# A change to a kernel

A Trainium2 kernel in raw Bass for eight cores. Each change is traced through the code before it is run; then its result is given, and at the end why.

## The inputs

From the reference program:

~~~python
kernel_name = 'mk_conv_preact_d1_conv_nchw384_be76ce'
_drawn_inputs = setup_inputs
def setup_inputs(seed: int = 0):
    np.random.seed(seed)
    _w = jnp.asarray
    def _rec_inputs():
        import jax
        import jax.numpy as jnp
        _gk = jax.random.key(seed)
        x = -4.65e-05 + 0.9999 * jax.random.normal(jax.random.fold_in(_gk, 1), (2, 384, 256, 256), jnp.float32)
        return x
    x = _rec_inputs()
    def _L0_conv_setup():
        import jax, jax.numpy as jnp
        import numpy as np
        B, DIM, H, W = (2, 384, 256, 256)
        HID = DIM * 1
        P = 8
        key = jax.random.key(seed)
        k0, k1, k2, k3, k4 = jax.random.split(key, 5)
        x = jax.random.normal(k0, (B, DIM, H, W), jnp.float32)
        fft_filter = jax.random.normal(k1, (HID, P, P // 2 + 1), jnp.float32)
        w_in = jax.random.normal(k2, (HID, DIM), jnp.float32) * (1.0 / np.sqrt(DIM))
        w_dw = jax.random.normal(k3, (HID, 1, 3, 3), jnp.float32) * (1.0 / 3.0)
        w_out = jax.random.normal(k4, (DIM, HID // 2), jnp.float32) * (1.0 / np.sqrt(HID // 2))
        return {'x': x, 'fft_filter': fft_filter, 'w_in': w_in, 'w_dw': w_dw, 'w_out': w_out}
    _L0_conv_all = _L0_conv_setup()
    _L0_conv_in = {k: v for k, v in _L0_conv_all.items() if k in ('fft_filter', 'w_in', 'w_dw', 'w_out', )}
    del _L0_conv_all
    return {
        "x": x,
        "L0_conv_fft_filter": _L0_conv_in["fft_filter"],
        "L0_conv_w_in": _L0_conv_in["w_in"],
        "L0_conv_w_dw": _L0_conv_in["w_dw"],
        "L0_conv_w_out": _L0_conv_in["w_out"],
    }
def setup_inputs(seed=0):
    import zlib
    import numpy as np
    out = dict(_drawn_inputs(seed))
    spreads = {}
    factors = {}
    for name, (base, spread) in spreads.items():
        noise = np.random.default_rng([zlib.crc32(name.encode()), seed]).standard_normal(out[name].shape)
        drawn = base * np.exp(spread * noise) if base else spread * noise
        out[name] = jnp.asarray(drawn.astype(out[name].dtype))
    for name, factor in factors.items():
        out[name] = (out[name] * factor).astype(out[name].dtype)
    return out
~~~

## The kernel

This version passes the check below. Parts that the changes do not touch are left out, as marked.

~~~python
from contextlib import ExitStack
import concourse.bass as bass
from concourse import mybir
F32 = mybir.dt.float32
F32R = mybir.dt.float32r
ALU = mybir.AluOpType
ACT = mybir.ActivationFunctionType
P = 128
EDGE = 8
NB, CH, H, W = 2, 384, 256, 256
CORES = 8
SIDE = H // 2
KT = CH // P
# ... lines 14 to 16 left out
SR = 2 * EDGE
OWN = SIDE // SR
STRIPS = OWN + 1
TW = SIDE + 2
NPAIR = 4
PARTS = SIDE // (NPAIR * EDGE)
# ... lines 23 to 31 stand in the diff
F_BANKS, M_BANKS, O_BANKS = 3, 2, 3
EARLY = 16
BN = 512
CHUNK = 2048
# ... lines 36 to 39 left out
LO = HID2 - P
def has_more(g):
    return g % PARTS == PARTS - 1 or g == GROUPS_X - 1
def pairs_of(g):
    first = g // PARTS * STRIP_PAIRS + g % PARTS * NPAIR
    return range(first, first + NPAIR + has_more(g)) if g < GROUPS_X else range(0)
def part_of(n):
    S, q = n // STRIP_PAIRS, n % STRIP_PAIRS
    p = min(q // NPAIR, (1 if S == OWN else PARTS - 1))
    return S * PARTS + p, q - p * NPAIR
FIRST_COLS = 3 * PC // 2
WINDOWS = ([(0, 1, SR - 1, 0, FIRST_COLS), (0, 1, SR - 1, FIRST_COLS, SIDE - FIRST_COLS)]
           + [(S, 0, SR, 0, SIDE) for S in range(1, OWN - 1)]
           + [(OWN - 1, 0, SR // 2, 0, SIDE), (OWN - 1, SR // 2, SR // 2, 0, SIDE), (OWN, 0, 1, 0, SIDE)])
# ... lines 54 to 60 stand in the diff
    return WINDOWS[w][1]
def win_rows(w):
    return WINDOWS[w][2]
def area(w):
    _, r0, nr, c0, nc = WINDOWS[w]
    return slice(r0, r0 + nr), slice(c0, c0 + nc)
def chunks(w):
    _, r0, nr, _, cols = WINDOWS[w]
    per = 512 // cols
    return [(max(r, r0), min(r + per, r0 + nr)) for r in range(r0 // per * per, r0 + nr, per)]
def out_products(w, p):
# ... lines 72 to 79 stand in the diff
    def meet(v):
        return all(a.start < b.stop and b.start < a.stop for a, b in zip(area(v), area(w)))
    return max([v + 1 for v in range(w) if meet(v)], default=0)
# ... lines 83 to 96 stand in the diff
            for name in names:
                use[name] = n
# ... lines 99 to 107 stand in the diff
    return sum(len(dma_taps(tile, v)) for v in range(w))
def dma_order(w):
    return [(k, i) for k in (2, 1, 0) for i in range(len(dma_taps(k, w)))]
PRODUCTS = [(w, k, i) for w in range(NW) for k, i in dma_order(w)]
# ... lines 112 to 115 left out
def centers_before(tile, w):
    return w - (sum(v < w for v in TENSOR_WINDOWS) if tile == 1 else 0)
def taps_before(tile, w):
    return sum(vector_taps(tile, v) for v in range(w))
def conv_kernel(nc, x_all, x_px, x_own, w_in, w_out, w_dw, filt, dft, dft_t, select, group_mean, diag, out):
    with ExitStack() as ctx:
        def sb(name, shape, dt=F32):
            return ctx.enter_context(nc.sbuf_tensor(name, shape, dt))
        def sem(name):
# ... lines 125 to 132 stand in the diff
        g1_hi = sb("g1_hi", [P, SR, SIDE], F32R)
        g1_lo = sb("g1_lo", [P, SR, SIDE], F32R)
        g2 = sb("g2", [P, SR, SIDE], F32R)
        pool_s = sb("pool_s", [P, 2])
        tf = sb("tf", [P, TFRING, CH])
        wi_hi = sb("wi_hi", [P, KT, CH], F32R)
        wi_lo = sb("wi_lo", [P, KT, CH], F32R)
        wo1_hi = sb("wo1_hi", [P, CH], F32R)
        wo1_lo = sb("wo1_lo", [P, CH], F32R)
        wo2_hi = sb("wo2_hi", [P, CH], F32R)
        wo2_lo = sb("wo2_lo", [P, CH], F32R)
        minus_one = sb("minus_one", [P, P], F32R)
        fil = sb("fil", [P, CH])
        dft_s = sb("dft_s", [P, P])
        dftt_s = sb("dftt_s", [P, P])
        taps = sb("taps", [P, KT, 10])
        beta = sb("beta", [P, KT])
# ... lines 150 to 162 left out
        ps = ctx.enter_context(nc.psum_tensor("ps", [P, 8, 512], F32))
# ... lines 164 to 172 left out
        fil_ready = sem("fil_ready")
# ... lines 174 to 176 left out
        beta_ready = sem("beta_ready")
        zeroed = sem("zeroed")
        wo2_padded = sem("wo2_padded")
        xt_in = [sem(f"xt_in{r}") for r in range(XRING)]
        b_done = sem("b_done")
# ... lines 182 to 185 left out
        tf_ready = sem("tf_ready")
        d_done = sem("d_done")
        emptied = sem("emptied")
        halo_ready = sem("halo_ready")
        tmp_ready = sem("tmp_ready")
        tap_in = [sem(f"tap_in{k}") for k in range(KT)]
        pool_step = sem("pool_step")
        center_ready = [sem(f"center_ready{k}") for k in range(KT)]
        diag_made = sem("diag_made")
        summed = sem("summed")
        tap = [sem(f"tap{k}") for k in range(KT)]
        gelu_ready = sem("gelu_ready")
        g_ready = sem("g_ready")
        g1_ready = sem("g1_ready")
        g2_ready = sem("g2_ready")
        w_done = sem("w_done")
        res_in = [sem(f"res_in{m}") for m in range(KT)]
        stored = [sem(f"stored{m}") for m in range(KT)]
# ... lines 204 to 206 left out
        def wait(eng, s, value):
            if value > 0:
                eng.wait_ge(s, value)
        def t_whole(S):
            return USE["right", S] + 1
        def dw_ops(w, k):
            strip, r0, nr, c0, cols = WINDOWS[w]
            dst = acc[:, k, r0:r0 + nr, c0:c0 + cols]
            centers, by_dmas, others = [], [], []
            for di in (-1, 0, 1):
                for dj in (-1, 0, 1):
                    if k == 1 and w in TENSOR_WINDOWS:
                        continue
                    op = (dst, t_buf[:, strip % 2, k, r0 + 1 + di:r0 + 1 + di + nr, c0 + 1 + dj:c0 + 1 + dj + cols],
                          taps[:, k, (di + 1) * 3 + dj + 1:(di + 1) * 3 + dj + 2])
                    by_dma = (di, dj) in dma_taps(k, w)
# ... lines 223 to 229 stand in the diff
            rows, cols = area(w)
            if w == 0:
                return tmp[P - LO:P, 0, rows, cols]
# ... lines 233 to 252 stand in the diff
        def bank(use):
            return ps[:, F_BANKS + M_BANKS + use % O_BANKS]
# ... lines 255 to 258 left out
        def t_bank(S, p, k):
            cols = PC if S < OWN else 2 * PC
            rows = SR if S < OWN else 1
            return bank(USE["t", S, p, k])[:, 0:rows * cols].rearrange("p (r c) -> p r c", c=cols)
        block = ctx.enter_context(nc.Block())
        @block.sync
        def _(sp):
            for dst, src in ((wi[:], w_in.rearrange("(k p) o -> p k o", p=P)),
# ... lines 267 to 269 left out
                             (wo_raw[P - LO:P, 1], w_out[P:HID2]),
                             (diag_s, diag),
# ... lines 272 to 285 stand in the diff
                if w >= NW - 2:
                    sp.wait_ge(emptied, USE["y", w, m, len(chunks(w)) - 1] + 1)
                elif w == NW - 3:
                    sp.wait_ge(late_res_in[m], 16)
                else:
# ... lines 291 to 306 stand in the diff
                                 x_all[n // NCHUNK, n % NCHUNK]).then_inc(chunk_in[n % RING], 16)
                    continue
                for i in range(CHUNK // BN):
# ... lines 310 to 326 stand in the diff
            sp.wait_ge(late_stored, 3 * KT * 16)
        @block.gpsimd
        def _(pool):
            nc.gpsimd.memset(wo2_lo[0:P - LO].bitcast(F32), 0.0).then_inc(wo2_padded, 1)
            pool.wait_ge(stat_ready, KT)
            nc.gpsimd.memset(t_buf[:, :, :, :, 0:1], 0.0).then_inc(zeroed, 1)
            nc.gpsimd.memset(t_buf[:, 0, :, 1, 1:TW], 0.0).then_inc(zeroed, 1)
            nc.gpsimd.memset(pool_s[:], 0.0).then_inc(pool_step, 1)
            def add_x(w, m):
                if not 0 <= w < NW - 2:
                    return
                pool.wait_ge(emptied, USE["y", w, m, len(chunks(w)) - 1] + 1)
                pool.dma_start(y_of(w, m), own(x_own, w, m), accum_op=ALU.add
                               ).then_inc(res_in[m] if w < NW - 3 else late_res_in[m], 16)
            def add_tap(w, n):
                if w >= NW or n >= len(dma_order(w)):
                    return
# ... lines 344 to 366 stand in the diff
            pe.wait_ge(set_in, 176)
            nc.tensor.matmul(ps[:, 7, 0:CH], sel_s, filt_s, start=True, stop=True).then_inc(filter_made, 1)
            def group_sum(n, bank):
# ... lines 370 to 372 left out
            def mean_share(bank):
                pe.wait_ge(gs, 13)
                for k in range(KT):
                    for c in range(KT):
                        mm = nc.tensor.matmul(ps[:, bank, k:k + 1], wi[:, c, k * P:(k + 1) * P], gst[:, 11:12],
                                              start=(c == 0), stop=(c == KT - 1))
                mm.then_inc(gp, 1)
# ... lines 380 to 392 stand in the diff
                if n >= PAIRS:
                    return
# ... lines 395 to 399 left out
            def mix(n):
                pe.wait_ge(lo_ready, n + 1)
                wait(pe, tf_ready, n - M_BANKS + 1)
                for k in range(KT):
# ... lines 404 to 409 left out
                    mm = nc.tensor.matmul(mix_bank(n), lo, wi_hi[:, k], start=False, stop=(k == KT - 1))
                mm.then_inc(a_done, 1)
            def through_mixing(n):
# ... lines 413 to 472 stand in the diff
                pe.wait_ge(halo_ready, win_strip(w) * KT)
                for n, (r0, r1) in enumerate(chunks(w)):
                    use = USE["taps", w, n]
                    wait(pe, emptied, use - O_BANKS + 1)
                    o = bank(use).rearrange("p (r c) -> p r c", c=SIDE)
                    for tap in range(9):
                        di, dj = tap // 3, tap % 3
                        mm = nc.tensor.matmul(o, tap_diag(tap),
                                              t_buf[:, win_strip(w) % 2, 1, r0 + di:r1 + di, dj:dj + SIDE],
                                              start=(tap == 0), stop=(tap == 8))
                    mm.then_inc(summed, 1)
# ... lines 484 to 492 left out
            pe.wait_ge(wo_split, 4)
            pe.wait_ge(wo2_padded, 1)
# ... lines 495 to 508 stand in the diff
        def _(act):
            def evacuate_forward(n):
                if n >= PAIRS:
                    return
                act.wait_ge(b_done, n + 1)
                wait(act, a_done, n - BXRING + 1)
                nc.scalar.activation(bx_hi[:, n % BXRING], dft_bank(n), ACT.Identity).then_inc(bx_ready, 1)
            def evacuate_rest(n):
# ... lines 517 to 519 left out
                nc.scalar.activation(bx_lo[:, n % BXRING], dft_bank(n), ACT.Identity).then_inc(lo_ready, 1)
            def buffer_free(S, k):
                if S >= 2:
                    w = S - 1
# ... lines 524 to 564 stand in the diff
                act.wait_ge(emptied, t_whole(S - 1))
                buffer_free(S, k)
# ... lines 567 to 573 stand in the diff
            def evacuate_taps(w, n):
                act.wait_ge(summed, TENSOR_WINDOWS.index(w) * len(chunks(w)) + n + 1)
                if n == 0:
                    act.wait_ge(g1_ready, there_before(w) * 2)
                r0, r1 = chunks(w)[n]
                nc.scalar.activation(acc[:, 1, r0:r1], bank(USE["taps", w, n]).rearrange("p (r c) -> p r c", c=SIDE),
                                     ACT.Copy, scale=-1.0).then_inc(emptied, 1)
            def center(w, k, h):
                if not 0 <= w < NW:
                    return
                if h == 0:
                    act.wait_ge(emptied, t_there(w))
# ... lines 586 to 593 left out
            def product(w, n, h):
                if n >= len(dma_order(w)):
                    return
                k, i = dma_order(w)[n]
                use = PRODUCTS.index((w, k, i))
                if h == 0 and use >= TMPS:
                    w_was, k_was, i_was = PRODUCTS[use - TMPS]
                    act.wait_ge(tap_in[k_was], (dma_taps_before(k_was, w_was) + i_was + 1) * 16)
                _, src, weight = dw_ops(w, k)[1][i]
                rows = half_rows(w, h)
                ins = nc.scalar.activation(tmp_rows(w, use)[:, rows], src[:, rows], ACT.Copy, scale=weight)
                if h == 1:
                    ins.then_inc(tmp_ready, 1)
            def gelu(w, k, h):
# ... lines 608 to 615 stand in the diff
                dst = src if k == 0 else gelu2(w)
                rows = half_rows(w, h)
                if rows.stop > rows.start:
# ... lines 619 to 621 left out
            def leading_part(w, k, h):
                if not 0 <= w < NW:
                    return
                if h == 0:
                    act.wait_ge(g_ready, w * 2 + (2 if k == 1 else 1))
                    wait(act, w_done, products_before(there_before(w)))
# ... lines 628 to 644 left out
            act.wait_ge(beta_ready, 1)
            for S in range(NW + 1):
                w = S
                def halves(task, *which):
                    return [lambda h=h: task(*which, h) for h in range(2)]
                def whole(task, *which):
                    return [lambda: task(*which)]
                l1, l2 = halves(leading_part, w - 1, 1), halves(leading_part, w, 2)
                c1, c2 = halves(center, w, 1), halves(center, w, 2)
# ... lines 654 to 659 stand in the diff
                    between = (
                        MOST * ([],),
                        ([], [], c2[:1], c2[1:], []),
                        (c1[:1], c1[1:], [], [], []),
                        ([], [], g2nd[:1], g2nd[1:], []),
                    )
                elif w == NW:
# ... lines 667 to 681 stand in the diff
                    )
                elif w == NW - 1:
                    between = (
                        MOST * ([],),
                        MOST * ([],),
# ... lines 687 to 699 stand in the diff
                    for i in range(MOST):
                        if i < len(pairs):
                            evacuate_forward(pairs[i] + AHEAD)
                        for task in between[p][i]:
# ... lines 704 to 713 stand in the diff
            nc.vector.tensor_copy(minus_one[:], diag_s).then_inc(diag_ready, 1)
            for k, hi in enumerate((wo1_hi, wo2_hi)):
                nc.vector.tensor_copy(hi[:], wo_raw[:, k]).then_inc(wo_split, 1)
            dve.wait_ge(wo_split, 2)
            for k, (hi, lo) in enumerate(((wo1_hi, wo1_lo), (wo2_hi, wo2_lo))):
                rows = slice(P - LO if k else 0, P)
# ... lines 720 to 722 left out
            nc.vector.tensor_copy(fil[:], ps[:, 7, 0:CH]).then_inc(fil_ready, 1)
# ... lines 724 to 769 left out
            def filtered(n):
                dve.wait_ge(a_done, n + 1)
                if n >= TFRING:
                    g = part_of(n - TFRING)[0]
                    dve.wait_ge(d_done, (g + 1) * KT + g // PARTS + has_more(g))
                nc.vector.tensor_tensor(tf[:, n % TFRING], mix_bank(n), fil[:], ALU.mult).then_inc(tf_ready, 1)
            def window(w):
                def first(op):
                    dst, src, weight = op
                    dve.wait_ge(emptied, t_there(w))
                    wait(dve, halo_ready, win_strip(w) * KT)
                    wait(dve, g_ready, there_before(w) * 2)
                    nc.vector.tensor_scalar(dst, src, weight, None, ALU.mult).then_inc(tap[0], 1)
# ... lines 783 to 792 stand in the diff
                    second = 2 if w in TENSOR_WINDOWS else 0
                    dve.wait_ge(gelu_ready, w * 2 + (2 if k == second else 1))
                    if k == 0:
                        if w in TENSOR_WINDOWS:
                            dve.wait_ge(emptied, USE["taps", w, len(chunks(w)) - 1] + 1)
                        else:
                            dve.wait_ge(tap[1], taps_before(1, w + 1))
                        a = acc[:, 1, *area(w)]
                        nc.vector.tensor_tensor(a, a, acc[:, 0, *area(w)], ALU.mult).then_inc(g_ready, 1)
                    else:
                        a = acc[P - LO:P, 2, *area(w)]
                        nc.vector.tensor_tensor(a, a, gelu2(w), ALU.mult).then_inc(g_ready, 1)
                todo = []
                for k in range(KT):
                    centers, _, others = dw_ops(w, k)
                    steps = [lambda o=centers[0]: first(o)] if k == 0 else []
                    n0 = len(steps)
# ... lines 810 to 815 stand in the diff
                c = c[2:]
                ops += c[:-3]
# ... lines 818 to 821 left out
            def rest_of_g(w, k):
                dve.wait_ge(g1_ready if k == 1 else g2_ready, w * 2 + 1)
                wait(dve, w_done, products_before(there_before(w)))
                if k == 1:
                    nc.vector.tensor_tensor(g1_lo[:, *area(w)], acc[:, 1, *area(w)],
                                            g1_hi[:, *area(w)].bitcast(F32), ALU.subtract).then_inc(g1_ready, 1)
# ... lines 828 to 845 left out
            for S in range(NW + 1):
# ... lines 847 to 859 left out
                elif w == NW - 1:
                    ops = last_taps[6:7] + rests[:1] + last_taps[7:9] + rests[1:]
                    left = last_taps[9:] + last_products
                    count = KT * len(chunks(w - 1))
                    for i in range(count):
                        ops += left[len(left) * i // count:len(left) * (i + 1) // count]
                        ops += [lambda w=w, i=i: plus_x(w - 1, i)]
                elif w == NW:
# ... lines 868 to 874 stand in the diff
                    late = ops.pop()
                at = 0
                for p in range(PARTS):
                    pairs = pairs_of(S * PARTS + p + 1)
# ... lines 879 to 884 stand in the diff
                        at = until
                        if i < len(pairs):
                            filtered(pairs[i])
def _constants(np):
    rows = np.arange(EDGE)
# ... lines 890 to 919 left out
def kernel(x, L0_conv_fft_filter, L0_conv_w_in, L0_conv_w_dw, L0_conv_w_out):
# ... lines 921 to 932 left out
    for b in range(NB):
        image = np.ascontiguousarray(x[b][inner].reshape(KT, P, NCHUNK, CHUNK).transpose(0, 2, 1, 3))
        for c in range(CORES // NB):
            turn = slice(None, None, -1 if c // 2 else 1), slice(None, None, -1 if c % 2 else 1)
            mine = x[b][(slice(None), *turn)]
            taps = w_dw[order][:, 0][(slice(None), *turn)]
            filt = fft[order][:, reverse] if c // 2 != c % 2 else fft[order]
# ... lines 940 to 946 stand in the diff
                    if S < OWN:
# ... lines 948 to 957 stand in the diff
                **shared,
# ... lines 959 to 975 left out
~~~

## The check

Each version is built for the chip and then run in the instruction-level simulator with its race detector on. The run must end, and the outputs must be finite and agree with the reference within bounds. A version can fail by a data race, a semaphore race, a deadlock, NaN or inf, wrong values, a read of memory that it has not written, or a refusal by the build. The simulator fills memory that was never written with NaN and refuses most reads of bytes that still belong to an earlier tile.

## Change 1, to the kernel above

~~~diff
--- before.py
+++ after.py
@@ -23,9 +23,11 @@
 GROUPS_X = OWN * PARTS + 2
 PC = NPAIR * EDGE
 MOST = NPAIR + 1
-XRING = 3
+UNIT = 2
+XRING = 6
 STRIP_PAIRS = PARTS * NPAIR + 1
 PAIRS = OWN * STRIP_PAIRS + 2 * NPAIR + 1
+UNITS = -(-PAIRS // UNIT)
 AHEAD = 3
 BXRING = AHEAD + 2
 TFRING = 2 * NPAIR + 1
@@ -54,7 +56,8 @@
 NW = len(WINDOWS)
 TENSOR_WINDOWS = (NW - 3, NW - 2)
 SUMMED_AFTER = {(NW - 3, 1): NW - 3, (NW - 3, PARTS - 1): NW - 2}
-PRODUCT_LATER = {0: 1, NW - 3: 5}
+PRODUCT_LATER = {0: 1, **{w: 4 for w in range(2, NW - 3)}, NW - 3: 5}
+OUT_FROM = {1: 0, 2: 2, 3: 6}
 def win_strip(w):
     return WINDOWS[w][0]
 def win_first(w):
@@ -72,8 +75,10 @@
     if not 0 <= w < NW:
         return []
     every = [(m, n) for m in range(KT) for n in range(len(chunks(w)))]
-    per = -(-len(every) // (PARTS - 1))
-    return every[per * (p - 1):per * p] if p else []
+    if p == 0:
+        return []
+    first, last = (len(every) * OUT_FROM.get(v, 12) // 12 for v in (p, p + 1))
+    return every[first:last]
 def products_before(w, p=0):
     return sum(KT * len(chunks(v)) for v in range(w)) + sum(len(out_products(w, v)) for v in range(p))
 def there_before(w):
@@ -83,14 +88,40 @@
 def half_rows(w, h):
     mid = win_rows(w) // 2
     return slice(0, mid) if h == 0 else slice(mid, win_rows(w))
+def bank_jobs(S, p):
+    g = S * PARTS + p
+    inverses = [("t", S, p, k) for k in range(KT)] if g < GROUPS_X else []
+    inverses += [("right", S)] if g < GROUPS_X and has_more(g) else []
+    outs = [("y", S - 1, m, c) for m, c in out_products(S - 1, p)]
+    slots = [[] for _ in range(MOST)]
+    if len(pairs_of(g + 1)) < NPAIR:
+        slots[0] = inverses + outs
+        return slots
+    last = len(pairs_of(g + 1)) - 1
+    for i, name in enumerate(inverses):
+        slots[min(i, 2)].append(name)
+    for i, name in enumerate(outs):
+        slots[max(0, last - (len(outs) - 1 - i))].append(name)
+    return slots
+COLUMNS = {"t": 4 * 3, "right": 5, "y": 20}
+PAIR_COLUMNS = 40
+def tensor_share(S, p, i):
+    work, until = 0, 0
+    for v in range(PARTS):
+        pairs = pairs_of(S * PARTS + v + 1)
+        for n in range(len(pairs)):
+            work += PAIR_COLUMNS
+            if (v, n) == (p, i):
+                until = work
+            work += sum(COLUMNS[job[0]] for job in bank_jobs(S, v)[n])
+        if (v, len(pairs)) == (p, i):
+            until = work
+    return until / work
 def _bank_uses():
     use, n = {}, 0
     for S in range(NW + 1):
         for p in range(PARTS):
-            g = S * PARTS + p
-            names = [("t", S, p, k) for k in range(KT)] if g < GROUPS_X else []
-            names += [("right", S)] if g < GROUPS_X and has_more(g) else []
-            names += [("y", S - 1, m, c) for m, c in out_products(S - 1, p)]
+            names = sum(bank_jobs(S, p), [])
             if (S, p) in SUMMED_AFTER:
                 w = SUMMED_AFTER[S, p]
                 names += [("taps", w, c) for c in range(len(chunks(w)))]
@@ -99,9 +130,8 @@
                 n += 1
     return use
 USE = _bank_uses()
-DMA_TAPS = (((0, 1), (0, -1)), ((0, 1), (0, -1)), ((0, 1),))
+DMA_TAPS = (((0, 1), (0, -1)), (), ((0, 1), (0, -1)))
 TMPS = 2
-TAPS_SLOT = (GROUPS_X - 3) % XRING
 def dma_taps(tile, w):
     return DMA_TAPS[tile] if 2 <= w < NW - 3 else ()
 def dma_taps_before(tile, w):
@@ -125,8 +155,8 @@
             return ctx.enter_context(nc.semaphore(name))
         t_buf = sb("t_buf", [P, 2, KT, SR + 2, TW])
         acc = sb("acc", [P, KT, SR, SIDE])
-        y = sb("y", [P, 2, SR, SIDE])
-        xt = sb("xt", [P, XRING, MOST, CH])
+        y = sb("y", [P, KT, SR, SIDE])
+        xt = sb("xt", [P, XRING, UNIT, CH])
         bx_hi = sb("bx_hi", [P, BXRING, CH], F32R)
         bx_lo = sb("bx_lo", [P, BXRING, CH], F32R)
         tmp = sb("tmp", [P, TMPS, SR, SIDE])
@@ -223,7 +253,7 @@
                     (centers if (di, dj) == (0, 0) else by_dmas if by_dma else others).append(op)
             return centers, by_dmas, others
         def tap_diag(tap):
-            return xt[:, TAPS_SLOT].rearrange("p q c -> p (q c)")[:, tap * P:(tap + 1) * P]
+            return xt[:].rearrange("p u q c -> p (u q c)")[:, tap * P:(tap + 1) * P]
         def tmp_rows(w, use):
             return tmp[:, use % TMPS, area(w)[0]]
         def gelu2(w):
@@ -233,20 +263,10 @@
             return t_buf[P - LO:P, win_strip(w) % 2, 2, rows, 1 + cols.start:1 + cols.stop]
         def t_there(w):
             return USE["t", 0, 1, KT - 1] + 1 if w == 0 else t_whole(win_strip(w))
-        y_last = xt[:, (GROUPS_X - 2) % XRING, 0].rearrange("p (m c) -> p m c", m=KT)
+        y_last = xt[:, XRING - 1, UNIT - 1].rearrange("p (m c) -> p m c", m=KT)
         def y_of(w, m):
             rows, cols = area(w)
-            if w == NW - 1:
-                return y_last[:, m:m + 1]
-            if w >= NW - 4 and m == KT - 1:
-                return tmp[:, 0 if w == NW - 4 else 1, rows]
-            return y[:, (w + m) % 2, rows, cols]
-        def y_stored_before(w, m):
-            if w >= NW - 4 and m == KT - 1:
-                return 0, 0
-            if w > NW - 4:
-                return (w + m + NW - 4) % 2, NW - 3
-            return (0, w + 1) if m == KT - 1 else (m + 1, w)
+            return y_last[:, m:m + 1] if w == NW - 1 else y[:, m, rows, cols]
         def own(x, w, m):
             first, cols = win_strip(w) * SR - 1 + win_first(w), area(w)[1]
             return x[m, :, first:first + win_rows(w), cols]
@@ -272,14 +292,14 @@
                              (dft_s[:], dft), (dftt_s[:], dft_t), (sel_s, select), (filt_s, filt),
                              (taps[:], w_dw.rearrange("(k p) o -> p k o", p=P))):
                 sp.dma_start(dst, src).then_inc(set_in, 16)
-            def load(g):
-                if g >= GROUPS_X:
-                    return
-                if g >= XRING:
-                    sp.wait_ge(b_done, pairs_of(g - XRING)[-1] + 1)
-                pairs = NPAIR + has_more(g)
-                sp.dma_start(xt[:, g % XRING, 0:pairs].rearrange("p q c -> p (q c)"), x_px[g, :, 0:pairs * CH]
-                             ).then_inc(xt_in[g % XRING], 16)
+            def load(u):
+                if u >= UNITS:
+                    return
+                if u >= XRING:
+                    sp.wait_ge(b_done, (u - XRING + 1) * UNIT)
+                pairs = min(UNIT, PAIRS - u * UNIT)
+                sp.dma_start(xt[:, u % XRING, 0:pairs].rearrange("p q c -> p (q c)"), x_px[u, :, 0:pairs * CH]
+                             ).then_inc(xt_in[u % XRING], 16)
             def store(w, m):
                 if not 0 <= w < NW:
                     return
@@ -291,16 +311,16 @@
                     sp.wait_ge(res_in[m], (w + 1) * 16)
                 sp.dma_start(own(out, w, m), y_of(w, m)).then_inc(stored[m] if w < NW - 3 else late_stored, 16)
             def load_late_x():
-                for m in range(KT - 1):
+                for m in range(KT):
                     sp.wait_ge(stored[m], (NW - 3) * 16)
-                sp.wait_ge(g_ready, (NW - 3) * 2)
                 sp.wait_ge(b_done, PAIRS)
                 for w in (NW - 2, NW - 1):
                     for m in range(KT):
                         sp.dma_start(y_of(w, m), own(x_own, w, m)).then_inc(late_x_in, 16)
             for n in range(KT * NCHUNK):
                 if n == KT * NCHUNK - EARLY:
-                    load(0)
+                    for u in range(2):
+                        load(u)
                 wait(sp, chunk_used, n - RING + 1)
                 if n < IN_PIECES:
                     sp.dma_start(ring[:, n % RING],
@@ -310,17 +330,22 @@
                     piece = slice(i * BN, (i + 1) * BN)
                     sp.dma_start(ring[:, n % RING, piece], x_all[n // NCHUNK, n % NCHUNK, :, piece]
                                  ).then_inc(piece_in[n - IN_PIECES][i], 16)
-            for g in range(1, XRING):
-                load(g)
+            for u in range(2, XRING):
+                load(u)
+            u = XRING
             for S in range(NW + 1):
                 for p in range(PARTS):
-                    load(S * PARTS + p + XRING)
-                    if p == 0:
-                        store(S - 2, 2)
-                        if S == NW - 2:
+                    pairs = pairs_of(S * PARTS + p + 1)
+                    while u < UNITS and pairs and (u - XRING + 1) * UNIT <= pairs[-1] + 1 + AHEAD:
+                        load(u)
+                        u += 1
+                    if p < 2:
+                        store(S - 2, p + 1)
+                        if (S, p) == (NW - 2, 1):
                             load_late_x()
-                    elif p >= 2:
-                        store(S - 1, p - 2)
+                    elif p == 2:
+                        store(S - 1, 0)
+            store(NW - 1, 1)
             store(NW - 1, 2)
             for m in range(KT):
                 sp.wait_ge(stored[m], (NW - 3) * 16)
@@ -344,23 +369,20 @@
                 k, i = dma_order(w)[n]
                 if i:
                     pool.wait_ge(tap_in[k], (dma_taps_before(k, w) + i) * 16)
-                elif k:
-                    pool.wait_ge(center_ready[k], centers_before(k, w + 1))
                 else:
-                    pool.wait_ge(tap[0], taps_before(0, w + 1))
+                    pool.wait_ge(tap[k], taps_before(k, w + 1))
                 use = PRODUCTS.index((w, k, i))
                 pool.wait_ge(pool_step, use + 1)
                 pool.wait_ge(tmp_ready, use + 1)
                 nc.gpsimd.tensor_tensor(pool_s[:, 1:2], pool_s[:, 0:1], pool_s[:, 0:1], ALU.add).then_inc(pool_step, 1)
                 pool.dma_start(dw_ops(w, k)[1][i][0], tmp_rows(w, use), accum_op=ALU.add).then_inc(tap_in[k], 16)
             for S in range(NW + 1):
-                last = sum(len(t) for t in DMA_TAPS) - 1
-                for n in range(last):
-                    add_tap(S, n)
-                    if n == last // 2:
-                        add_x(S - 1, 0)
+                add_tap(S, 0)
+                add_tap(S, 1)
+                add_x(S - 1, 0)
+                add_tap(S, 2)
+                add_tap(S, 3)
                 add_x(S - 1, 1)
-                add_tap(S, last)
                 add_x(S - 1, 2)
         @block.tensor
         def _(pe):
@@ -380,13 +402,13 @@
             def forward(n):
                 if n >= PAIRS:
                     return
-                g, q = part_of(n)
+                u, q = divmod(n, UNIT)
                 if q == 0:
-                    pe.wait_ge(xt_in[g % XRING], (g // XRING + 1) * 16)
+                    pe.wait_ge(xt_in[u % XRING], (u // XRING + 1) * 16)
                 wait(pe, lo_ready, n - F_BANKS + 1)
                 for k in range(KT):
                     mm = nc.tensor.matmul(dft_bank(n)[:, k * P:(k + 1) * P],
-                                          xt[:, g % XRING, q, k * P:(k + 1) * P], dft_s[:],
+                                          xt[:, u % XRING, q, k * P:(k + 1) * P], dft_s[:],
                                           start=(k == 0), stop=(k == KT - 1))
                 mm.then_inc(b_done, 1)
             def rest(n):
@@ -413,60 +435,58 @@
                 forward(n + AHEAD)
                 mix(n)
                 rest(n + AHEAD - 1)
-            def inverse(S, p):
+            by_patch = dftt_s[:].rearrange("f (a r c) -> f a r c", a=2, c=EDGE)
+            def inverse(S, p, k):
                 g = S * PARTS + p
-                if g >= GROUPS_X:
-                    return
                 pairs = pairs_of(g)
-                pe.wait_ge(tf_ready, pairs[-1] + 1)
-                if g == 0:
-                    pe.wait_ge(beta_ready, 1)
-                    pe.wait_ge(fil_ready, 1)
-                below = S == OWN
-                by_patch = dftt_s[:].rearrange("f (a r c) -> f a r c", a=2, c=EDGE)
+                if k == 0:
+                    pe.wait_ge(tf_ready, pairs[-1] + 1)
+                    if g == 0:
+                        pe.wait_ge(beta_ready, 1)
+                        pe.wait_ge(fil_ready, 1)
+                use = USE["t", S, p, k]
+                wait(pe, emptied, use - O_BANKS + 1)
+                for q in range(NPAIR):
+                    o = t_bank(S, p, k)
+                    if S == OWN:
+                        o = o[:, 0, q * 2 * EDGE:(q + 1) * 2 * EDGE].rearrange("p (a c) -> p a c", a=2)
+                        px = by_patch[:, :, 0]
+                    else:
+                        o = o[:, :, q * EDGE:(q + 1) * EDGE]
+                        px = dftt_s[:]
+                    mm = nc.tensor.matmul(o, tf[:, pairs[q] % TFRING, k * P:(k + 1) * P], px,
+                                          start=True, stop=True)
+                mm.then_inc(d_done, 1)
+            def inverse_right(S):
+                use = USE["right", S]
+                pairs = pairs_of(min((S + 1) * PARTS, GROUPS_X) - 1)
+                wait(pe, emptied, use - O_BANKS + 1)
+                px = (by_patch[:, 0, 0, 0:2] if S == OWN
+                      else dftt_s[:].rearrange("f (r c) -> f r c", c=EDGE)[:, :, 0])
                 for k in range(KT):
-                    use = USE["t", S, p, k]
-                    wait(pe, emptied, use - O_BANKS + 1)
-                    for q in range(NPAIR):
-                        o = t_bank(S, p, k)
-                        if below:
-                            o = o[:, 0, q * 2 * EDGE:(q + 1) * 2 * EDGE].rearrange("p (a c) -> p a c", a=2)
-                            px = by_patch[:, :, 0]
-                        else:
-                            o = o[:, :, q * EDGE:(q + 1) * EDGE]
-                            px = dftt_s[:]
-                        mm = nc.tensor.matmul(o, tf[:, pairs[q] % TFRING, k * P:(k + 1) * P], px,
-                                              start=True, stop=True)
-                    mm.then_inc(d_done, 1)
-                if has_more(g):
-                    use = USE["right", S]
-                    wait(pe, emptied, use - O_BANKS + 1)
-                    px = by_patch[:, 0, 0, 0:2] if below else dftt_s[:].rearrange("f (r c) -> f r c", c=EDGE)[:, :, 0]
-                    for k in range(KT):
-                        mm = nc.tensor.matmul(bank(use)[:, k * SR:k * SR + px.shape[1]],
-                                              tf[:, pairs[NPAIR] % TFRING, k * P:(k + 1) * P], px,
-                                              start=True, stop=True)
-                    mm.then_inc(d_done, 1)
-            def outward(S, p):
-                w = S - 1
-                todo = out_products(w, p)
-                if todo and todo[0] == (0, 0):
+                    mm = nc.tensor.matmul(bank(use)[:, k * SR:k * SR + px.shape[1]],
+                                          tf[:, pairs[NPAIR] % TFRING, k * P:(k + 1) * P], px,
+                                          start=True, stop=True)
+                mm.then_inc(d_done, 1)
+            def outward(w, m, n):
+                if (m, n) == (0, 0):
                     pe.wait_ge(g1_ready, (w + 1) * 2)
                     pe.wait_ge(g2_ready, (w + 1) * 2)
-                for m, n in todo:
-                    use = USE["y", w, m, n]
-                    wait(pe, emptied, use - O_BANKS + 1)
-                    r0, r1 = chunks(w)[n]
-                    cols = area(w)[1]
-                    c = cols.stop - cols.start
-                    o = bank(use)[:, 0:(r1 - r0) * c].rearrange("p (r c) -> p r c", c=c)
-                    mw = slice(m * P, (m + 1) * P)
-                    nc.tensor.matmul(o, wo1_hi[:, mw], g1_hi[:, r0:r1, cols], start=True, stop=False)
-                    nc.tensor.matmul(o, wo1_lo[:, mw], g1_hi[:, r0:r1, cols], start=False, stop=False)
-                    nc.tensor.matmul(o, wo1_hi[:, mw], g1_lo[:, r0:r1, cols], start=False, stop=False)
-                    nc.tensor.matmul(o, wo2_hi[:, mw], g2[:, r0:r1, cols], start=False, stop=False)
-                    nc.tensor.matmul(o, wo2_lo[:, mw], g2[:, r0:r1, cols],
-                                     start=False, stop=True).then_inc(w_done, 1)
+                use = USE["y", w, m, n]
+                wait(pe, emptied, use - O_BANKS + 1)
+                r0, r1 = chunks(w)[n]
+                cols = area(w)[1]
+                c = cols.stop - cols.start
+                o = bank(use)[:, 0:(r1 - r0) * c].rearrange("p (r c) -> p r c", c=c)
+                mw = slice(m * P, (m + 1) * P)
+                nc.tensor.matmul(o, wo1_hi[:, mw], g1_hi[:, r0:r1, cols], start=True, stop=False)
+                nc.tensor.matmul(o, wo1_lo[:, mw], g1_hi[:, r0:r1, cols], start=False, stop=False)
+                nc.tensor.matmul(o, wo1_hi[:, mw], g1_lo[:, r0:r1, cols], start=False, stop=False)
+                nc.tensor.matmul(o, wo2_hi[:, mw], g2[:, r0:r1, cols], start=False, stop=False)
+                nc.tensor.matmul(o, wo2_lo[:, mw], g2[:, r0:r1, cols],
+                                 start=False, stop=True).then_inc(w_done, 1)
+            def bank_job(name, *which):
+                {"t": inverse, "right": inverse_right, "y": outward}[name](*which)
             def sum_taps(w):
                 pe.wait_ge(diag_made, 9)
                 pe.wait_ge(emptied, t_there(w))
@@ -495,14 +515,11 @@
             for S in range(NW + 1):
                 for p in range(PARTS):
                     pairs = pairs_of(S * PARTS + p + 1)
-                    for n in pairs[:2]:
-                        through_mixing(n)
-                    inverse(S, p)
-                    for n in pairs[2:NPAIR]:
-                        through_mixing(n)
-                    outward(S, p)
-                    for n in pairs[NPAIR:]:
-                        through_mixing(n)
+                    for i, jobs in enumerate(bank_jobs(S, p)):
+                        if i < len(pairs):
+                            through_mixing(pairs[i])
+                        for job in jobs:
+                            bank_job(*job)
                     if (S, p) in SUMMED_AFTER:
                         sum_taps(SUMMED_AFTER[S, p])
         @block.scalar
@@ -524,41 +541,36 @@
                     act.wait_ge(tap[k], taps_before(k, w + 1))
                     if k == 2:
                         act.wait_ge(g_ready, w * 2 + 1)
-            def evacuate_inverse(S, p):
-                g = S * PARTS + p
-                if g >= GROUPS_X:
-                    return
-                done = KT * g + S
-                below = S == OWN
-                rows, cols = (1, 2 * PC) if below else (SR, PC)
+            def evacuate_inverse(S, p, k):
+                done = KT * (S * PARTS + p) + S
+                rows, cols = (1, 2 * PC) if S == OWN else (SR, PC)
+                act.wait_ge(d_done, done + k + 1)
+                if p == 0:
+                    buffer_free(S, k)
+                nc.scalar.activation(t_buf[:, S % 2, k, 2:2 + rows, 1 + p * cols:1 + (p + 1) * cols],
+                                     t_bank(S, p, k), ACT.Identity, bias=beta[:, k:k + 1]).then_inc(emptied, 1)
+            def evacuate_right(S):
+                act.wait_ge(d_done, KT * min((S + 1) * PARTS, GROUPS_X) + S + 1)
+                rows = 1 if S == OWN else SR
                 for k in range(KT):
-                    act.wait_ge(d_done, done + k + 1)
-                    if p == 0:
-                        buffer_free(S, k)
-                    nc.scalar.activation(t_buf[:, S % 2, k, 2:2 + rows, 1 + p * cols:1 + (p + 1) * cols],
-                                         t_bank(S, p, k), ACT.Identity, bias=beta[:, k:k + 1]).then_inc(emptied, 1)
-                if has_more(g):
-                    act.wait_ge(d_done, done + KT + 1)
-                    for k in range(KT):
-                        last = nc.scalar.activation(t_buf[:, S % 2, k, 2:2 + rows, TW - 1],
-                                                    bank(USE["right", S])[:, k * SR:k * SR + rows],
-                                                    ACT.Identity, bias=beta[:, k:k + 1])
-                    last.then_inc(emptied, 1)
-            def evacuate_out(S, p):
-                w = S - 1
+                    last = nc.scalar.activation(t_buf[:, S % 2, k, 2:2 + rows, TW - 1],
+                                                bank(USE["right", S])[:, k * SR:k * SR + rows],
+                                                ACT.Identity, bias=beta[:, k:k + 1])
+                last.then_inc(emptied, 1)
+            def evacuate_out(w, m, n):
                 if w >= NW - 2:
                     return
-                for i, (m, n) in enumerate(out_products(w, p)):
-                    act.wait_ge(w_done, products_before(w, p) + i + 1)
-                    if n == 0:
-                        m_was, windows = y_stored_before(w, m)
-                        wait(act, stored[m_was], windows * 16)
-                    r0, r1 = chunks(w)[n]
-                    dst = y_of(w, m)[:, r0 - win_first(w):r1 - win_first(w)]
-                    c = dst.shape[2]
-                    nc.scalar.activation(dst, bank(USE["y", w, m, n])[:, 0:(r1 - r0) * c
-                                                                      ].rearrange("p (r c) -> p r c", c=c),
-                                         ACT.Identity).then_inc(emptied, 1)
+                act.wait_ge(w_done, products_before(w) + m * len(chunks(w)) + n + 1)
+                if n == 0:
+                    wait(act, stored[m], there_before(w) * 16)
+                r0, r1 = chunks(w)[n]
+                dst = y_of(w, m)[:, r0 - win_first(w):r1 - win_first(w)]
+                c = dst.shape[2]
+                nc.scalar.activation(dst, bank(USE["y", w, m, n])[:, 0:(r1 - r0) * c
+                                                                  ].rearrange("p (r c) -> p r c", c=c),
+                                     ACT.Identity).then_inc(emptied, 1)
+            def evacuate(name, *which):
+                {"t": evacuate_inverse, "right": evacuate_right, "y": evacuate_out}[name](*which)
             def halo(S, k):
                 if not 1 <= S < STRIPS:
                     return
@@ -567,7 +579,7 @@
                 nc.scalar.activation(t_buf[:, S % 2, k, 0:2], t_buf[:, (S - 1) % 2, k, SR:SR + 2],
                                      ACT.Identity).then_inc(halo_ready, 1)
             def make_diag():
-                act.wait_ge(b_done, pairs_of(GROUPS_X - 3)[-1] + 1)
+                act.wait_ge(b_done, PAIRS)
                 for n in range(9):
                     nc.scalar.activation(tap_diag(n), minus_one[:].bitcast(F32), ACT.Copy,
                                          scale=taps[:, 1, n:n + 1]).then_inc(diag_made, 1)
@@ -608,8 +620,8 @@
                 if not 0 <= w < NW:
                     return
                 if h == 0:
-                    if k == 0 and dma_taps(0, w):
-                        act.wait_ge(tap_in[0], dma_taps_before(0, w + 1) * 16)
+                    if dma_taps(k, w):
+                        act.wait_ge(tap_in[k], dma_taps_before(k, w + 1) * 16)
                     else:
                         act.wait_ge(tap[k], taps_before(k, w + 1))
                 src = (acc[:, 0] if k == 0 else acc[0:LO, 2])[:, *area(w)]
@@ -654,6 +666,7 @@
                 if w in TENSOR_WINDOWS:
                     c1 = [lambda n=n, w=w: evacuate_taps(w, n) for n in range(len(chunks(w)))]
                 m = [halves(product, w, n) for n in range(sum(len(t) for t in DMA_TAPS))] if w < NW else []
+                before = halves(gelu, w - 1, 0) if w - 1 in PRODUCT_LATER and w > 1 else []
                 g0, g2nd = halves(gelu, w, 0), halves(gelu, w, 2)
                 h0, h1, h2 = (whole(halo, S, k) for k in range(KT))
                 if w == 0:
@@ -667,15 +680,15 @@
                     between = ((l1, [], [], [], []),) + (PARTS - 1) * (MOST * ([],),)
                 elif w == NW - 3:
                     between = (
-                        (l1[:1], l1[1:], c2, [], [make_diag]),
-                        ([], [], h0 + h1 + h2, [], c1[:1] + g0 + g2nd + c1[1:]),
+                        (c2, before[:1], before[1:], [], [make_diag]),
+                        (l1, [], h0 + h1 + h2, [], c1[:1] + g2nd + c1[1:]),
                         MOST * ([],),
                         ([], [], [], [], l2),
                     )
                 elif w == NW - 2:
                     c1_last, c2_last = halves(center, NW - 1, 1), halves(center, NW - 1, 2)
                     between = (
-                        (c2, l1, c2_last, c1_last, []),
+                        (c2, before + l1, c2_last, c1_last, []),
                         (g0, c1[:1] + g2nd + c1[1:], [], [], []),
                         (l2, [], [], [], []),
                         (halves(leading_part, w, 1), [], [], [], []),
@@ -687,13 +700,27 @@
                         (g2nd, g0, [], [], []),
                         ([], [], [], [], l2),
                     )
+                elif w == 1:
+                    before = halves(leading_part, 0, 2) + halves(gelu, 0, 0)
+                    between = (
+                        (before + l1[:1], l1[1:], c2[:1], c2[1:], []),
+                        (c1[:1], c1[1:], [], [], []),
+                        ([], [], h0, h1, h2),
+                        (g2nd[:1], g2nd[1:], g0[:1], g0[1:], l2),
+                    )
+                elif w == 2:
+                    between = (
+                        (l1[:1], l1[1:], c2[:1], c2[1:], m[0]),
+                        (m[1][:1], m[1][1:], c1[:1], c1[1:], []),
+                        ([], [], m[2][:1], m[2][1:], []),
+                        (m[3][:1], m[3][1:], g2nd[:1] + h0, g2nd[1:] + h1 + h2, l2),
+                    )
                 else:
-                    g_before = halves(leading_part, 0, 2) + halves(gelu, 0, 0) if w == 1 else []
                     between = (
-                        (g_before + l1[:1], l1[1:], c2[:1], c2[1:], m[0]),
-                        (c1[:1], c1[1:], m[1][:1], m[1][1:], m[2]),
-                        (m[3][:1], m[3][1:], m[4][:1] + h0, m[4][1:] + h1, h2),
-                        (g2nd[:1], g2nd[1:], g0[:1], g0[1:], l2),
+                        (c2, m[0], before[:1], before[1:], []),
+                        (l1[:1], l1[1:], c1[:1], c1[1:], []),
+                        (m[1][:1], m[1][1:], m[2][:1], m[2][1:], []),
+                        (m[3][:1], m[3][1:], g2nd[:1] + h0, g2nd[1:] + h1 + h2, l2),
                     )
                 for p in range(PARTS):
                     pairs = pairs_of(S * PARTS + p + 1)
@@ -704,10 +731,8 @@
                             task()
                         if i < len(pairs):
                             evacuate_rest(pairs[i] + AHEAD - 1)
-                        if i == 1:
-                            evacuate_inverse(S, p)
-                        if i == NPAIR - 1:
-                            evacuate_out(S, p)
+                        for job in bank_jobs(S, p)[i]:
+                            evacuate(*job)
         @block.vector
         def _(dve):
             dve.wait_ge(set_in, 176)
@@ -783,10 +808,7 @@
                 def other(k, n, op):
                     dst, src, weight = op
                     if n == 0:
-                        if dma_taps(k, w):
-                            dve.wait_ge(tap_in[k], dma_taps_before(k, w + 1) * 16)
-                        else:
-                            dve.wait_ge(center_ready[k], centers_before(k, w + 1))
+                        dve.wait_ge(center_ready[k], centers_before(k, w + 1))
                     wait(dve, tap[k], taps_before(k, w) + n)
                     nc.vector.scalar_tensor_tensor(dst, src, weight, dst, ALU.mult, ALU.add).then_inc(tap[k], 1)
                 def product(k):
@@ -810,6 +832,8 @@
                     steps += [lambda k=k, n=n, o=o, n0=n0: other(k, n + n0, o) for n, o in enumerate(others)]
                     todo.append(steps)
                 a, b, c = todo
+                if 2 <= w < NW - 2:
+                    return c + a + b[:-2], b[-2:], [lambda: product(2), lambda: product(0)]
                 ops = a[:-2]
                 for n in range(2):
                     ops += a[len(a) - 2 + n:len(a) - 1 + n] + c[n:n + 1]
@@ -868,7 +892,10 @@
                     ops = rests + [lambda w=w, i=i: plus_x(w - 1, i) for i in range(KT)]
                 elif w:
                     ops[0:0] = rests[:1]
-                    ops[4:4] = rests[1:]
+                    if w == 1 or w - 1 not in PRODUCT_LATER:
+                        ops[4:4] = rests[1:]
+                    else:
+                        ops[5:5] = rests[1:]
                 if w - 1 in PRODUCT_LATER:
                     ops[PRODUCT_LATER[w - 1]:PRODUCT_LATER[w - 1]] = [late]
                 if w in PRODUCT_LATER:
@@ -879,6 +906,8 @@
                     for i in range(len(pairs) + 1):
                         part = p + (i + 1) / (len(pairs) + 1)
                         done = (part - 1.4) / (PARTS - 1.4) if w == 0 else part / PARTS
+                        if 1 <= S < OWN:
+                            done = tensor_share(S, p, i)
                         until = max(at, int(len(ops) * done + 1e-6))
                         for op in ops[at:until]:
                             op()
@@ -940,7 +969,7 @@
             n = SIDE // EDGE + 1
             patches = mine[inner, :n * EDGE, :n * EDGE].reshape(CH, n, EDGE, n, EDGE).transpose(1, 3, 2, 4, 0)
             patches = patches.reshape(n, n, EDGE * EDGE, CH)
-            px = np.zeros((GROUPS_X, P, MOST, CH), np.float32)
+            px = np.zeros((UNITS, P, UNIT, CH), np.float32)
             for g in range(GROUPS_X):
                 S, p = g // PARTS, g % PARTS
                 for q in range(NPAIR + has_more(g)):
@@ -948,10 +977,11 @@
                         pair = patches[2 * S:2 * S + 2, p * NPAIR + q]
                     else:
                         pair = patches[n - 1, 2 * (p * NPAIR + q):2 * (p * NPAIR + q) + 2]
-                    px[g, :pair.shape[0] * EDGE * EDGE, q] = pair.reshape(-1, CH)
+                    u, at = divmod(pairs_of(g)[q], UNIT)
+                    px[u, :pair.shape[0] * EDGE * EDGE, at] = pair.reshape(-1, CH)
             maps.append({
                 "x_all": image,
-                "x_px": px.reshape(GROUPS_X, P, MOST * CH),
+                "x_px": px.reshape(UNITS, P, UNIT * CH),
                 "x_own": np.ascontiguousarray(mine[:, :SIDE, :SIDE].reshape(KT, P, SIDE, SIDE)),
                 "w_dw": np.ascontiguousarray(np.concatenate([taps.reshape(CH, 9), filt[:, 0, 0:1]], axis=1)),
                 "filt": np.ascontiguousarray(filt.reshape(CH, -1).T),
~~~

### Trace

1. The diff, hunk by hunk.
- Constants: `UNIT = 2`, `XRING = 6`, `UNITS`.
- `PRODUCT_LATER` gains windows 2 to NW-4; `OUT_FROM` re-cuts the output products.
- `bank_jobs` and `tensor_share` are new; `_bank_uses` now numbers banks by `bank_jobs`.
- `DMA_TAPS` takes tile 1's taps away and gives tile 2 a second one.
- `y` grows to KT tiles; `xt` becomes [P, 6, 2, CH]; `tap_diag` and `y_last` are re-addressed within it.
- SP loads go by unit, on `xt_in`/`b_done`, and the stores are rearranged.
- `add_tap` waits on `tap[k]`.
- PE jobs and ACT evacuations go by the slots of `bank_jobs`. `make_diag` waits for `PAIRS`.
- `gelu` waits on `tap_in[k]`.
- ACT's `between` tables change for S=1, 2, the middle, NW-3 and NW-2.
- DVE: `other` waits on the centre, `window` returns another order for 2 <= w < NW-2, and the op placement changes.
- The host packs `px` by unit.

2. Numbers. OWN=8, PARTS=4, GROUPS_X=34, STRIP_PAIRS=17, PAIRS=8*17+9=145, UNITS=73 (the last holds one pair). Windows: 0 and 1 on strip 0, 2 to 7 on strips 1 to 6, 8 and 9 on strip 7, 10 on strip 8. So NW=11 and `TENSOR_WINDOWS`=(8,9).

3. Does SBUF still fit? `y` adds 8192 bytes and `xt` goes from 23040 to 18432, a net of +3584. The printed tensors in bytes: t_buf 56160, acc 24576, y 24576, xt 18432, bx 15360, tmp 16384, g1/g2 24576, tf 13824, wi_hi/lo 9216, wo 6144, minus_one 512, fil 1536, dft 1024, small ones 140. These total 212460, against about 208 KiB from the Trainium skill's page "SBUF — State Buffer". Lines 150 to 162 are left out, so this stays open with a few hundred bytes printed margin.

4. Can unit loads starve PE or overwrite a slot? `load(u)` waits for `b_done >= (u-5)*2`. Unit 6 waits for 2, the end of unit 0, which had slot 0. Unit 72 waits for 134, the end of unit 66 (pairs 132 and 133), which is in slot 0 as well. During S=0, p=0 PE reaches `forward(10)`, which is unit 5 and is loaded before the loop. The SP condition admits u while 2(u-5) <= pairs[-1]+4, and PE reaches that count without later loads. The ring holds.

5. Are the output products all covered? For 12 products: p=1 [0:2], p=2 [2:6], p=3 [6:12]. For 3 products: p=1 none, p=2 [0:1], p=3 [1:3]. PE and ACT both walk `bank_jobs`, and the `w_done` value `products_before(w) + m*len(chunks)+n+1` matches the (m, n) order. This count is sound.

6. DMA taps of tile 2: the first `add_tap` waits for `tap[2]` at `taps_before(2, w+1)`, so DVE has finished the tile. The next waits on `tap_in[2]`, and `gelu` waits for `dma_taps_before(k, w+1) * 16`. That chain is ordered. Products follow gelu, so DVE touches the tile only afterwards.

7. Gelu order in a middle window, w=5. ACT does g2nd at p=3 of S=5 and gelu(5,0) as `before` at p=0 of S=6. DVE's `second` is 0, so `product(2)` waits for `gelu_ready` 5*2+1=11 and `product(0)` for 12. Gelu 2 makes it 11, DVE gives `g_ready` 11, and ACT's l2 waits for w*2+1=11. These agree.

8. The same question for w=8, a tensor window. The NW-3 table drops g0: before it held `c1[:1] + g0 + g2nd + c1[1:]`, now `c1[:1] + g2nd + c1[1:]`. gelu(8,0) moves to the NW-2 table, `(c2, before + l1, ...)`, in S=9. DVE keeps the line `second = 2 if w in TENSOR_WINDOWS else 0` and `dve.wait_ge(gelu_ready, w * 2 + (2 if k == second else 1))`. For w=8, `product(2)` therefore waits for 18 and `product(0)` for 17, although gelu 2 now comes first.

9. Values at that point. Windows 0 to 7 give 16 gelus; gelu(7,0) is `before` in S=8, p=0. gelu(8,2) at S=8, p=1, slot 4 makes 17. Next on ACT comes p=3, slot 4: l2 = `leading_part(8, 2)`, which does `act.wait_ge(g_ready, w * 2 + 1)` = 17. The table tasks run for every i, pairs or not.

10. Who brings `g_ready` from 16 to 17? Only DVE's products do. `window(8)` falls under `2 <= w < NW - 2` and returns `[lambda: product(2), lambda: product(0)]`; 8 is in `PRODUCT_LATER`, so `late = ops.pop()` takes the last, `product(0)`, into S=9. The lines that assemble the returned lists are left out, but the printed order puts `product(2)` first. It waits for `gelu_ready` 18. That needs gelu(8,0), which ACT issues in S=9, behind l2. ACT waits for `g_ready` 17, DVE waits for `gelu_ready` 18, and both queues are in order. Neither moves, and SP's and Pool's later waits hang behind them.

11. Could another increment rescue it? `gelu_ready` comes from ACT's gelu, whose next call is behind l2. `g_ready` comes only from the two products, and product(0) sits behind product(2). Nothing rescues it.

12. A second place, further on. In S=9, p=1, `pairs_of` is empty, so `slots[0]` holds y(8,0,0). ACT evacuates it at i=0, before the taps of window 9 at i=1. Call the taps uses n and n+1 and this y use n+2. Its evacuation raises `emptied` to n+1, which is what PE waits for before y(8,0,1), use n+3, in the same bank as taps use n, still unread. PE would overwrite that bank against ACT's read, a race. The old code evacuated at i=3, after the taps. This is reached only if S=8 finishes.

13. `tap_diag` now spans 1152 of `xt`'s 4608 elements, and `y_last` the last 384. `make_diag` waits for `b_done` 145, so all `xt` reads are over, and the areas are disjoint.

14. Weighing. The wait cycle at window 8, with ACT at `g_ready` 17 and DVE at `gelu_ready` 18, holds on every schedule and comes before the PSUM bank race of S=9. The unseen space total is a smaller doubt. The forecast is a deadlock in S=8.

Verdict before the run: it deadlocks (chance of passing: 3 in 100).

### Result

The version deadlocked.

~~~text
DeadlockException: Deadlock detected!
simulate(): machine quiescent with 22 timeline(s) still parked — deadlock:
  Core 0: ACT waits for DVE, DVE waits for ACT.
  Core 0: ACT is stuck at I-4550 (Activation, kernel.py:603): emptied (Sem141) is 5 and must be >= 6. DVE I-7637 (TensorTensor, kernel.py:864) would add 1, but comes 585 instructions after I-6645, where DVE is stuck; 211 more instructions would add to it.
  Core 0: DVE is stuck at I-6645 (TensorScalarPtr, kernel.py:807): emptied (Sem141) is 5 and must be >= 6. ACT I-4554 (Activation, kernel.py:550) would add 1, bu
~~~

## Trying a fix

ACT and DVE both wait for `emptied` 6 and find 5. Six is `t_there(0)`: uses 0 to 2 are the inverses of S=0, p=0, uses 3 to 5 those of p=1. ACT's wait is in `center(0, 2, 0)`, DVE's in `first` of window 0. `bank_jobs` moved the third inverse from slot 1 to slot 2, where `between` tasks run before jobs, so `c2[:1]` blocks the evacuation behind it, likely I-4554. I-7637 is far behind DVE's own wait. The repair must put c2 after that evacuation: slots 3 and 4 keep the per-slot jobs. Two later order faults are mended too: window 8 now has gelu 2 first, so `second` must be 0 there (steps 8 to 10), and in S=9 the taps of window 9 must be evacuated before y(8,0,0) (step 12).

~~~diff
--- before.py
+++ after.py
@@ -673,5 +673,5 @@
                     between = (
                         MOST * ([],),
-                        ([], [], c2[:1], c2[1:], []),
+                        ([], [], [], c2[:1], c2[1:]),
                         (c1[:1], c1[1:], [], [], []),
                         ([], [], g2nd[:1], g2nd[1:], []),
@@ -690,5 +690,5 @@
                     between = (
                         (c2, before + l1, c2_last, c1_last, []),
-                        (g0, c1[:1] + g2nd + c1[1:], [], [], []),
+                        (g0 + c1[:1] + g2nd + c1[1:], [], [], [], []),
                         (l2, [], [], [], []),
                         (halves(leading_part, w, 1), [], [], [], []),
@@ -813,5 +813,5 @@
                     nc.vector.scalar_tensor_tensor(dst, src, weight, dst, ALU.mult, ALU.add).then_inc(tap[k], 1)
                 def product(k):
-                    second = 2 if w in TENSOR_WINDOWS else 0
+                    second = 2 if w == NW - 2 else 0
                     dve.wait_ge(gelu_ready, w * 2 + (2 if k == second else 1))
                     if k == 0:
~~~

The sixth evacuation now precedes both centre halves, and DVE reaches tile 2's taps only in p=2. At window 8, `product(2)` waits for 17 and `product(0)` for 18, matching ACT's order. In S=9 ACT restores the order of bank uses, with gelu and taps before the output as in the old kernel. No space is added. The main risk is a hidden wait in `center` or a hidden assembly line meeting the new late products; the printed counts otherwise close. Chance of passing: 77 in 100.

The patched version passed the check.

The run confirms that the three edits together give a program that ends with right values. None was tested alone, and the version was not run on a chip. The first hunk cures the fault by order: `c2` stands behind the evacuation it counts. It starts that centre one slot later and keeps the jobs per slot. The hunks for window 8 and for the taps of window 9 follow from the printed waits but are not proven by this run.

## Why change 1 failed

The rule comes from the code: an in-order queue must not wait for a count that can be reached only through its own later instruction. The table row and the wait of `center` also stand in the kernel before the change, where ACT evacuated all three inverses of a part at i=1, ahead of the tasks of slot 2. A chip would hang too: by the Trainium skill's page "PSUM — Partial Sum Buffer", ScalarE's queue is strict FIFO, and the only other additions to `emptied`, those of DVE, come behind DVE's own wait for the same 6.

The trace in hindsight. The outcome was right, by a wrong cause. Step 14 is false in "a deadlock in S=8": the first stop is in S=0. No step compared the three inverse slots with the printed `w == 0` table, which the diff leaves unchanged, although step 1 noted that the evacuations now go by the slots of `bank_jobs`. The cycle of steps 8 to 11 recounts from the printed lines (`g_ready` 17 against `gelu_ready` 18), leaning partly on left-out assembly lines, and the race of step 12 recounts too. Neither was run by itself: S=0 stopped the failing version first, and the patched version mends both. Step 3's open space total is settled: the version was built and simulated.

To carry over. When a change spreads evacuations over later slots of an in-order queue, compare, for the first strip too, each task's wait count with the evacuations already issued ahead of it, since tasks in a slot run before that slot's jobs.
